# A change to a kernel

A Trainium2 kernel in raw Bass. Each change is traced through the code before it is run; then its result is given, and at the end why.

## The inputs

From the reference program:

~~~python
kernel_name = 'mk_xattn_ffn_d2_seqx_r8_e258b0'
~~~

The reference program's inputs, by name, type and shape:

~~~text
x: float32 [4, 256, 256]
ctx_1024: float32 [4, 256, 128]
fside_BxS2xS2_0: float32 [4, 256, 256]
L0_xattn_Wq: float32 [128, 128]
L0_xattn_bq: float32 [128]
L0_xattn_Wk: float32 [128, 128]
L0_xattn_bk: float32 [128]
L0_ffn_w_fc: float32 [1024, 256]
L0_ffn_w_proj: float32 [256, 1024]
L1_ffn_Wq: float32 [256, 512]
L1_ffn_keys: float32 [4, 128, 2, 64]
L1_ffn_e_down: float32 [2048, 256]
L1_ffn_e_up: float32 [2048, 256]
~~~

## The kernel

This version passes the check below. Parts that the changes do not touch are left out, as marked.

~~~python
from contextlib import ExitStack
import concourse.bass as bass
import numpy as np
from concourse import mybir
ALU = mybir.AluOpType
ACT = mybir.ActivationFunctionType
F32 = mybir.dt.float32
BF16 = mybir.dt.bfloat16
U32 = mybir.dt.uint32
AX = mybir.AxisListType
P = 128
MAGIC = 12582912.0
LN_EPS = 1e-5
SQ_EPS = 1e-6
SQ_MAX = 127.0
TB_BLOCK = 64
# ... lines 17 to 22 stand in the diff
    C = ctx_1024.shape[2]
    HID = w_fc.shape[0]
    H, NK, _, DK = keys.shape
    E = e_down.shape[0]
    K = 8
    NT = B * S // P
    TPB = S // P
    EROWS = E // NK
    NS = len(SHRINKS)
# ... lines 32 to 37 stand in the diff
            return ctx.enter_context(nc.sbuf_tensor(name, shape, dt))
        def sem(name):
            return ctx.enter_context(nc.semaphore(name))
        X = sb("X", [P, NT, D])
        CTX = sb("CTX", [P, NT, C])
        GUW = sb("GUW", [P, NT, D])
        ctxT = sb("ctxT", [P, B * S])
        XN = sb("XN", [P, NT, D])
        EU = sb("EU", [P, EROWS, D])
        EDT = sb("EDT", [P, 2, E])
        keysT = sb("keysT", [P, H, NK])
# ... lines 49 to 56 stand in the diff
        slot16 = sb("slot16", [P, 1])
        iota8 = sb("iota8", [P, 1, K])
        stats = sb("stats", [P, NT, 6])
        mv = sb("mv", [P, NT, 2])
        rstd = sb("rstd", [P, NT])
# ... lines 62 to 65 left out
        arena = sb("arena", [P, ARENA])
        def cut(at, n, dt=F32):
            v = arena[:, at:at + n]
            return v if dt == F32 else v.bitcast(dt)
        KI = 1024
        W = cut(0, 4 * KI)
        W1T = cut(4 * KI, 2 * KI).rearrange("p (k o) -> p k o", k=2)
# ... lines 73 to 89 stand in the diff
        xs = cut(0, 2 * KI).rearrange("p (n d) -> p n d", n=NT)
        ws = cut(2 * KI, 2 * KI).rearrange("p (n d) -> p n d", n=NT)
        xwq = cut(4 * KI, 2 * KI, BF16).rearrange("p (b w n d) -> p b w n d", b=B, w=2, n=2)
        xwT = cut(6 * KI, 2 * KI, BF16).rearrange("p (b w k t) -> p b w k t", b=B, w=2, k=2)
        hh = cut(8 * KI, 2 * KI).rearrange("p (n o) -> p n o", n=NT)
        wsb = cut(10 * KI, 1 * KI).rearrange("p (b o) -> p b o", b=B)
        sg = cut(11 * KI, 1 * KI).rearrange("p (n i) -> p n i", n=NT)
# ... lines 97 to 115 left out
        m_ws = sb("m_ws", [P, B, 2])
        m_w2 = sb("m_w2", [P, B])
# ... lines 118 to 129 left out
        nmax = sb("nmax", [P, NT])
        esum = sb("esum", [P, NT])
        rsum = sb("rsum", [P, NT])
# ... lines 133 to 135 left out
        fin = sb("fin", [P, H, K])
        pk = sb("pk", [P, H, K], U32)
        pab = sb("pab", [P, 2, H, K], U32)
        pabf = sb("pabf", [P, 2, H, K])
        isel = sb("isel", [P, 2, H, K])
        hi = sb("hi", [P, H, K])
        coef = sb("coef", [P, H, K])
# ... lines 143 to 149 stand in the diff
        s_const = sem("s_const")
        s_pool = sem("s_pool")
        s_dve = sem("s_dve")
# ... lines 153 to 165 stand in the diff
            sp.dma_start(W0[:, 0, :], wq0).then_inc(ld["w0"], 16)
            sp.dma_start(W0[:, 1, :], wk0).then_inc(ld["w0"], 16)
            sp.dma_start(bq[:, :], bq0.rearrange("(p o) -> p o", o=1)).then_inc(ld["b0"], 16)
            sp.dma_start(bk[:, :], bk0.rearrange("(p o) -> p o", o=1)).then_inc(ld["b0"], 16)
            sp.dma_start(X[:, :, :], x.rearrange("b (n p) d -> p (b n) d", p=P)).then_inc(ld["x"], 16)
            sp.dma_start(W[:, 0:2 * CH].rearrange("p (n d) -> p n d", d=D),
                         w_fc.rearrange("(n p) d -> p n d", p=P)).then_inc(ld["wfc"], 16)
            sp.dma_start(KY, keys.rearrange("h k a d -> k h (a d)")).then_inc(ld["keys"], 16)
            sp.dma_start(GUW[:, :, :], fside.rearrange("b (n p) d -> p (b n) d", p=P)).then_inc(ld["guw"], 16)
            sp.dma_start(W[:, 2 * CH:4 * CH].rearrange("p (n d) -> p n d", d=HID),
# ... lines 176 to 181 stand in the diff
                sp.wait_ge(s["d_y"], t + 1)
                sp.dma_start(ov[t], yo[:, t % 2, :]).then_inc(s[f"stored{t % 2}"], 16)
            for i in range(2):
                sp.wait_ge(s[f"stored{i}"], 16 * (NT // 2))
        @block.gpsimd
        def _(pool):
            n = [0]
            def link(ins):
                n[0] += 1
                ins.then_inc(s_pool, 1)
                pool.wait_ge(s_pool, n[0])
            link(pool.memset(ident[:, :], 0.0))
# ... lines 194 to 202 stand in the diff
            link(last)
            for q in range(4):
                link(pool.memset(slot16[32 * q:32 * q + 32, :], 16.0 * q))
            link(pool.iota(iota8[:, 0, :], pattern=[[1, K]], base=0, channel_multiplier=0,
                           allow_small_or_imprecise_dtypes=True))
            link(pool.memset(s_slack[:, :], 0.0))
            pool.memset(s_slack[:, :], 0.0).then_inc(s_const, 1)
            def square_hidden(i):
                m, half = i // 2, i % 2
# ... lines 212 to 227 stand in the diff
            pool.iota(iotaI, pattern=[[1, P], [0, 32]], base=0, channel_multiplier=0,
# ... lines 229 to 235 stand in the diff
                return last
            pe.wait_ge(s_const, 1)
            pe.wait_ge(ld["ctx"], 16)
            for i in range(2):
                for n in range(4):
                    last = pe.transpose(bank[1 + i][:, n * P:n * P + P], CTX[:, 4 * i + n, :], ident[:, :])
                last.then_inc(s["ctxT_t"], 1)
            pe.wait_ge(ld["w0"], 32)
# ... lines 244 to 327 stand in the diff
                        last = pe.matmul(bk2(4 + b)[:, n, :], h2T[:, k, at:at + P], W2T[:, k, :],
                                         start=(k == 0), stop=(k == HID // P - 1))
# ... lines 330 to 336 stand in the diff
                for k in range(2):
                    for r in range(2):
                        last = pe.matmul(bk2(4 + b)[:, r, k * P:k * P + P], ones[:, :], dg[:, b, k, r, :],
                                         start=True, stop=True)
                last.then_inc(s["c_bc_t"], 1)
            for b in range(B):
# ... lines 343 to 349 stand in the diff
                for n in range(2):
                    for k in range(2):
                        pe.matmul(bk2(b)[:, n, :], xwT[:, b, 0, k, n * P:n * P + P], xwT[:, b, 1, k, :],
                                  start=(k == 0), stop=(k == 1))
                pe.wait_ge(s["c_pre"], b + 1)
                for k in range(2):
                    last = pe.matmul(bank[4 + b][:, k * P:k * P + P], ones[:, :], dw[:, b, k, :],
# ... lines 357 to 369 left out
            for b in range(B):
                pe.wait_ge(s["c_quant2"], b + 1)
                qv = bank[b][:, 0:256].bitcast(BF16).rearrange("p (w n t) -> p w n t", w=2, n=2)
# ... lines 373 to 376 left out
            for b in range(B):
                pe.wait_ge(s["c_q2T_e"], b + 1)
                for n in range(2):
                    pe.matmul(bk2(b)[:, n, :], a2T[:, b, 0, n * P:n * P + P], a2T[:, b, 1, :], start=True, stop=True)
                pe.wait_ge(s["c_pre2"], b + 1)
                for k in range(2):
                    last = pe.matmul(bank[4 + b][:, k * P:k * P + P], ones[:, :], dw[:, b, k, :],
                                     start=True, stop=True)
                last.then_inc(s["c_y_t"], 1)
            def pre(b):
# ... lines 387 to 393 stand in the diff
                        pe.wait_ge(s["d_q_e"], 2 * b + 1)
                    for h in range(2):
                        for k in range(2):
                            c0 = (2 * i + h) * P
                            last = pe.matmul(bk2(6)[:, h, :], WQ1[:, k, c0:c0 + P], xT4[:, b % 2, k, :],
# ... lines 399 to 411 left out
            def experts(b, lo, hi_):
                for i in range(lo, hi_):
# ... lines 414 to 416 left out
                    for r in range(2):
                        for k in range(2):
                            at = (2 * i + r) * P
# ... lines 420 to 444 left out
            pe.wait_ge(ld["wq1"], 16)
            pe.wait_ge(ld["eu"], 16)
# ... lines 447 to 463 left out
        def _(act):
            act.wait_ge(s_const, 1)
            for i in range(2):
                act.wait_ge(s["ctxT_t"], i + 1)
# ... lines 468 to 507 stand in the diff
                    if c < 2:
                        at = c * 512 + i * 256
# ... lines 510 to 542 stand in the diff
            for b in range(B):
                act.wait_ge(s["c_ratio"], b + 1)
                act.activation(sm[:, b, 1, :], tmpa[:, b, :], ACT.Sqrt).then_inc(s["c_root"], 1)
            for b in range(B):
                act.wait_ge(s["c_pre"], b + 1)
                act.activation(xwq[:, b, 0], xs[:, 2 * b:2 * b + 2, :], ACT.Identity, bias=nmagic[:, 0:1])
                act.activation(xwq[:, b, 1], ws[:, 2 * b:2 * b + 2, :], ACT.Identity,
                               bias=nmagic[:, 0:1]).then_inc(s["c_quant"], 1)
# ... lines 551 to 554 left out
            for b in range(B):
                act.wait_ge(s["c_h_t"], b + 1)
                act.copy(wsb[:, b, :], bank[4 + b][:, 0:256]).then_inc(s["c_wsb"], 1)
# ... lines 558 to 564 left out
            for b in range(B):
                act.wait_ge(s["c_pre2"], b + 1)
                act.activation(a2q[:, b].rearrange("p w n i -> p (w n i)"), a2[:, b].rearrange("p w n i -> p (w n i)"),
                               ACT.Identity, bias=nmagic[:, 0:1]).then_inc(s["c_quant2"], 1)
# ... lines 569 to 572 left out
            for b in range(B):
                act.wait_ge(s["c_y_t"], b + 1)
                act.copy(wsb[:, b, :], bank[4 + b][:, 0:256]).then_inc(s["c_wsb2"], 1)
            for b in range(B):
                std(b, 2, "ln4")
            def queries(b):
                act.wait_ge(s["d_xT_t"], b + 1)
                act.copy(xT4[:, b % 2], bk2(6)).then_inc(s["d_xT_e"], 1)
                for i in range(2):
                    act.wait_ge(s["d_q_t"], 2 * b + i + 1)
                    act.copy(qT4[:, b % 2, 2 * i:2 * i + 2, :], bk2(6)).then_inc(s["d_q_e"], 1)
            def gate(b, lo, hi_):
                for i in range(lo, hi_):
# ... lines 586 to 589 left out
                    act.activation(G[:, b % 2, 2 * i:2 * i + 2, :], bk2(4 + i % 2), ACT.Silu).then_inc(s["d_g_e"], 1)
# ... lines 591 to 597 left out
        def _(dve):
            n = [0]
            def link(ins):
                n[0] += 1
                ins.then_inc(s_dve, 1)
                dve.wait_ge(s_dve, n[0])
            def ln_stats(b, nt, name):
                for t in range(nt * b, nt * b + nt):
                    ins = dve.bn_stats(stats[:, t, :], X[:, t, :])
                link(ins)
                for t in range(nt * b, nt * b + nt):
                    ins = dve.bn_aggr(mv[:, t, :], stats[:, t, :])
                ins.then_inc(s[name + "_var"], 1)
            def ln_apply(b, nt, name):
                if nt == NT:
                    dve.wait_ge(s[name + "_std"], 1)
                else:
                    dve.wait_ge(s[name + "_std"], b + 1)
                link(dve.reciprocal(rstd[:, nt * b:nt * b + nt], rstd[:, nt * b:nt * b + nt]))
                for t in range(nt * b, nt * b + nt):
                    ins = dve.tensor_scalar(XN[:, t, :], X[:, t, :], mv[:, t, 0:1], rstd[:, t:t + 1],
                                            ALU.subtract, ALU.mult)
                    if nt == NT and t % 2:
# ... lines 621 to 696 stand in the diff
                dve.tensor_tensor(xb, xb, bk2(4 + b), ALU.add).then_inc(s["x2"], 1)
                dve.wait_ge(s["x2"], b + 1)
                ln_stats(b, 2, "ln3")
            for b in range(B):
                ln_apply(b, 2, "ln3")
            for b in range(B):
                dve.wait_ge(s["c_xT_t"], b + 1)
# ... lines 704 to 707 left out
                dve.tensor_tensor(tmpa[:, b, :], tmpa[:, b, :], tmpb[:, b, :], ALU.mult).then_inc(s["c_ratio"], 1)
            for b in range(B):
# ... lines 710 to 712 left out
                for k in range(2):
                    for r in range(2):
                        ins = dve.tensor_scalar(dg[:, b, k, r, :], ident[:, :], sm[:, b, r, k:k + 1], None, ALU.mult)
                ins.then_inc(s["c_diag"], 1)
# ... lines 717 to 719 left out
            for b in range(B):
# ... lines 721 to 728 left out
                for w, v in enumerate((xs, ws)):
                    for i in range(2):
                        vt = v[:, 2 * b + i, :]
                        ins = dve.tensor_scalar(vt, vt, rin[:, b, 2 * w + i:2 * w + i + 1], SQ_MAX, ALU.mult, ALU.min)
# ... lines 733 to 738 left out
            for b in range(B):
                dve.wait_ge(s["c_wsb"], b + 1)
                for i in range(2):
                    ins = dve.scalar_tensor_tensor(hh[:, 2 * b + i, :], bk2(b)[:, i, :], rsc[:, b, i:i + 1],
                                                   wsb[:, b, :], ALU.mult, ALU.mult)
                ins.then_inc(s["c_h"], 1)
            for b in range(B):
                dve.wait_ge(s["c_silu"], b + 1)
                sl = slice(2 * b, 2 * b + 2)
                dve.tensor_tensor(av[:, sl, :], sg[:, sl, :], hh[:, sl, C:2 * C], ALU.mult).then_inc(s["c_a"], 1)
# ... lines 749 to 756 left out
            for b in range(B):
# ... lines 758 to 760 left out
                for r in range(2):
                    ins = dve.tensor_scalar(dg[:, b, 0, r, :], ident[:, :], sm2[:, b, r:r + 1], None, ALU.mult)
                ins.then_inc(s["c_diag2"], 1)
            for b in range(B):
# ... lines 765 to 772 left out
                for i in range(4):
                    ins = dve.tensor_scalar(a4[:, i, :], a4[:, i, :], rin2[:, b, i:i + 1], SQ_MAX, ALU.mult, ALU.min)
# ... lines 775 to 777 left out
                dve.tensor_scalar(a4, a4, -SQ_MAX, MAGIC, ALU.max, ALU.add).then_inc(s["c_pre2"], 1)
            for b in range(B):
                dve.wait_ge(s["c_wsb2"], b + 1)
                for i in range(2):
                    ins = dve.scalar_tensor_tensor(yy[:, 2 * b + i, :], bk2(b)[:, i, :], rsc2[:, b, i:i + 1],
                                                   wsb[:, b, :], ALU.mult, ALU.mult)
                link(ins)
                xb = X[:, 2 * b:2 * b + 2, :]
                dve.tensor_tensor(xb, xb, yy[:, 2 * b:2 * b + 2, :], ALU.add).then_inc(s["x3"], 1)
# ... lines 787 to 790 left out
            dve.wait_ge(s_const, 2)
            def route(t):
                dve.wait_ge(s["d_sim_t"], t + 1)
                for h in range(H):
                    for a in range(2):
                        ins = dve.max(s12[:, h, a, :], bank[a][:, h * NK:h * NK + NK])
                link(ins)
                for h in range(H):
                    for a in range(2):
                        ins = dve.max_index(i12[:, h, a, :], s12[:, h, a, :], bank[a][:, h * NK:h * NK + NK])
                ins.then_inc(s["d_simread"], 1)
# ... lines 802 to 842 left out
                ins.then_inc(s["d_onehot"], 1)
# ... lines 844 to 855 left out
            def result(t):
# ... lines 857 to 859 left out
                dve.tensor_tensor(yo[:, t % 2, :], X[:, t, :], bk2(7)[:, t % 2, :], ALU.add).then_inc(s["d_y"], 1)
# ... lines 861 to 883 left out
~~~

## The check

Each version is built for the chip and then run in the instruction-level simulator with its race detector on. The run must end, and the outputs must be finite and agree with the reference within bounds. A version can fail by a data race, a semaphore race, a deadlock, NaN or inf, wrong values, a read of memory that it has not written, or a refusal by the build. The simulator fills memory that was never written with NaN and refuses most reads of bytes that still belong to an earlier tile.

## Change 1, to the kernel above

~~~diff
--- before.py
+++ after.py
@@ -17,6 +17,9 @@
 TB_MAX = 15.0
 TB_FLOOR = 1e-8
 SHRINKS = [float(np.float32(s)) for s in np.linspace(0.4, 1.0, 16)]
+SHRINK_STEP = 0.04
+STEPS = [round(s / SHRINK_STEP) for s in SHRINKS]
+MAGIC_BF = 192.0
 NOT_BEST = 9.0
 def build(nc, x, ctx_1024, fside, wq0, bq0, wk0, bk0, w_fc, w_proj, wq1, keys, e_down, e_up, out):
     B, S, D = x.shape
@@ -32,6 +35,7 @@
     CH = 1024
     NBLK = CH // TB_BLOCK
     NCH = 2 * HID * D // P // CH
+    NU = NCH * NS
     ctx = ExitStack()
     with ctx:
         def sb(name, shape, dt=F32):
@@ -49,8 +53,9 @@
         WQ1 = sb("WQ1", [P, 2, H * 2 * DK])
         ident = sb("ident", [P, P])
         identb = sb("identb", [P, P], BF16)
+        nidentb = sb("nidentb", [P, P], BF16)
         ones = sb("ones", [P, P])
-        magic = sb("magic", [P, 1])
+        magic_bf = sb("magic_bf", [P, 1])
         nmagic = sb("nmagic", [P, 1])
         lneps = sb("lneps", [P, 1])
         stab = sb("stab", [P, 1, NS])
@@ -73,17 +78,22 @@
         W2T = cut(6 * KI, 2 * KI).rearrange("p (k o) -> p k o", k=HID // P)
         h2T = cut(8 * KI, 8 * KI).rearrange("p (k t) -> p k t", k=HID // P)
         xnT = cut(16 * KI, 2 * KI).rearrange("p (k t) -> p k t", k=2)
-        qu = cut(18 * KI, CH)
-        qy = cut(19 * KI, 2 * CH).rearrange("p (s n) -> p s n", s=2)
+        qu = cut(18 * KI, 2 * CH).rearrange("p (s n) -> p s n", s=2)
+        qy = cut(20 * KI, CH, BF16).rearrange("p (s n) -> p s n", s=2)
         qr = cut(21 * KI, CH, BF16).rearrange("p (s n) -> p s n", s=2)
         qd = cut(22 * KI, 2 * CH).rearrange("p (s n) -> p s n", s=2)
+        EUf = EU[:, :, :].rearrange("p e d -> p (e d)")
+        qp = EUf[:, 0:3 * CH].bitcast(BF16).rearrange("p (s c n) -> p s c n", s=2, c=3)
+        qf = EUf[:, 3 * CH:4 * CH].rearrange("p (s b n) -> p s b n", s=2, b=NBLK)
+        stepI = cut(31 * KI, CH, BF16).rearrange("p (j c) -> p j c", j=NS)
+        qt = cut(32 * KI, CH)
         ED = cut(24 * KI, 4 * KI).rearrange("p (e d) -> p e d", e=EROWS)
         KY = cut(28 * KI, 512).rearrange("p (h c) -> p h c", h=H)
         W0 = cut(28 * KI + 512, 512).rearrange("p (w c) -> p w c", w=4)
         hr = cut(29 * KI, 1024).rearrange("p (s n) -> p s n", s=2)
-        err = cut(30 * KI, NBLK * NS).rearrange("p (b j) -> p b j", b=NBLK)
-        errm = cut(30 * KI + 256, NBLK * NS).rearrange("p (b j) -> p b j", b=NBLK)
-        qs = cut(30 * KI + 512, 8 * NBLK).rearrange("p (s b) -> p s b", s=8)
+        err = cut(30 * KI, 2 * NBLK * NS).rearrange("p (s b j) -> p s b j", s=2, b=NBLK)
+        errm = cut(30 * KI + 512, NBLK * NS).rearrange("p (b j) -> p b j", b=NBLK)
+        qs = cut(30 * KI + 768, 10 * NBLK).rearrange("p (s b) -> p s b", s=10)
         qkT = cut(8 * KI, 2 * KI).rearrange("p (w t) -> p w t", w=2)
         att = cut(10 * KI, 2 * KI).rearrange("p (n m) -> p n m", n=NT)
         attT = cut(12 * KI, 2 * KI).rearrange("p (n m) -> p n m", n=NT)
@@ -143,7 +153,8 @@
         cres = sb("cres", [P, H, K])
         pack = sb("pack", [P, 5, H * K], BF16)
         packT = sb("packT", [P, 5, H * K], BF16)
-        bank = [ctx.enter_context(nc.psum_tensor(f"bank{i}", [P, 512], F32)) for i in range(8)]
+        pair = [ctx.enter_context(nc.psum_tensor(f"pair{i}", [P, 1024], F32)) for i in range(4)]
+        bank = [pair[i // 2][:, i % 2 * 512:i % 2 * 512 + 512] for i in range(8)]
         def bk2(i):
             return bank[i][:, :].rearrange("p (a n) -> p a n", a=2)
         ld = {n: sem("ld_" + n) for n in ("x", "ctx", "guw", "w0", "b0", "wfc", "wproj", "wq1", "keys", "ed", "eu")}
@@ -153,13 +164,15 @@
         s_act = sem("s_act")
         names = """w0T_t w0T_e ctxT_t ctxT_e keyT_t keyT_e qk_t qk_e energy_t negmax probs_exp probs xT_t xT_e
             attT_t attT_e attn_t x1 ln1_var ln1_std ln1 guwT_t guwT_e ln2_var ln2_std ln2 x2T_t x2T_e edT_t edT_e
-            scaled absolute rounded_y rounded diff squared wquant wT_t wT_e f1_t f1_e hsq f2_t x2
+            scaled absolute part1 rest1 part2 part3 y_act y_dve clipped diff squared folded reduced wquant wT_t wT_e f1_t f1_e hsq f2_t x2
             ln3_var ln3_std ln3 c_xT_t c_ratio c_root c_diag c_bc_t c_pre c_quant c_qT_t c_qT_e c_h_t c_wsb c_h
             c_silu c_a c_aT_t c_ratio2 c_root2 c_diag2 c_bc2_t c_pre2 c_quant2 c_q2T_t c_q2T_e c_y_t c_wsb2 x3
             ln4_var ln4_std ln4 d_xT_t d_xT_e d_q_t d_q_e d_sim_t d_simread d_g_t d_g_e d_onehot d_c_t d_c_e
             d_up_t d_y stored0 stored1""".split()
         s = {n: sem("s_" + n) for n in names}
         block = ctx.enter_context(nc.Block())
+        def on_act(g):
+            return 0 < g < NU and g % 2 == 1
         @block.sync
         def _(sp):
             sp.dma_start(CTX[:, :, :], ctx_1024.rearrange("b (n p) c -> p (b n) c", p=P)).then_inc(ld["ctx"], 16)
@@ -176,6 +189,7 @@
                          w_proj.rearrange("(n p) d -> p n d", p=P)).then_inc(ld["wproj"], 16)
             sp.dma_start(ED, e_down.rearrange("(n p) d -> p n d", p=P)).then_inc(ld["ed"], 16)
             sp.dma_start(WQ1[:, :, :], wq1.rearrange("(n p) c -> p n c", p=P)).then_inc(ld["wq1"], 16)
+            sp.wait_ge(s["reduced"], NU)
             sp.dma_start(EU[:, :, :], e_up.rearrange("(n p) d -> p n d", p=P)).then_inc(ld["eu"], 16)
             ov = out.rearrange("b (n p) d -> (b n) p d", p=P)
             for t in range(NT):
@@ -194,9 +208,10 @@
             link(pool.affine_select(out=ident[:, :], in_=ident[:, :], compare_op=ALU.not_equal, fill=1.0, base=0,
                                     pattern=[[-1, P]], channel_multiplier=1))
             pool.tensor_copy(identb[:, :], ident[:, :])
+            pool.tensor_scalar(nidentb[:, :], ident[:, :], -1.0, None, ALU.mult)
             pool.memset(ones[:, :], 1.0)
-            pool.memset(magic[:, :], MAGIC)
             pool.memset(nmagic[:, :], -MAGIC)
+            pool.memset(magic_bf[:, :], MAGIC_BF)
             pool.memset(lneps[:, :], LN_EPS)
             for j in range(NS):
                 last = pool.memset(stab[:, 0, j:j + 1], SHRINKS[j])
@@ -212,16 +227,25 @@
                 pool.wait_ge(s["f1_e"], i + 1)
                 pool.tensor_tensor(h2T[:, m, half * 512:half * 512 + 512], hr[:, i % 2, :], hr[:, i % 2, :],
                                    ALU.mult).then_inc(s["hsq"], 1)
-            for c in range(NCH):
-                for j in range(NS):
-                    g = c * NS + j
-                    pool.wait_ge(s["rounded_y"], g + 1)
-                    if g >= 2:
-                        pool.wait_ge(s["diff"], g - 1)
-                    pool.tensor_scalar(qr[:, j % 2, :], qy[:, j % 2, :], MAGIC + TB_MAX, MAGIC, ALU.min,
-                                       ALU.subtract).then_inc(s["rounded"], 1)
-                    if c in (1, 2) and 4 <= j < 12:
-                        square_hidden((c - 1) * 8 + j - 4)
+            def split(c):
+                pool.wait_ge(s["part1"], c + 1)
+                pool.tensor_tensor(qt, qu[:, c % 2, :], qp[:, c % 2, 0, :], ALU.subtract).then_inc(s["rest1"], 1)
+                pool.wait_ge(s["part2"], c + 1)
+                pool.tensor_tensor(qp[:, c % 2, 2, :], qt, qp[:, c % 2, 1, :], ALU.subtract
+                                   ).then_inc(s["part3"], 1)
+            split(0)
+            for g in range(NU):
+                pool.wait_ge(s["squared"], g + 1)
+                if g >= 2:
+                    pool.wait_ge(s["reduced"], g - 1)
+                sq = qd[:, g % 2, :].rearrange("p (b n) -> p b n", b=NBLK)
+                pool.tensor_tensor(qf[:, g % 2], sq[:, :, 0:32], sq[:, :, 32:64], ALU.add).then_inc(s["folded"], 1)
+                if g % NS == 8 and g // NS + 1 < NCH:
+                    split(g // NS + 1)
+                if 27 <= g < 35:
+                    square_hidden(g - 27)
+                if 43 <= g < 51:
+                    square_hidden(g - 35)
             pool.wait_ge(s["x3"], B)
             pool.iota(iotaJ, pattern=[[1, 64], [0, 32]], base=0, channel_multiplier=0,
                       allow_small_or_imprecise_dtypes=True)
@@ -229,7 +253,7 @@
                       allow_small_or_imprecise_dtypes=True).then_inc(s_const, 1)
         @block.tensor
         def _(pe):
-            def t4(dst, src, idn, name):
+            def t4(dst, src, idn):
                 for k in range(2):
                     for n in range(2):
                         last = pe.transpose(dst[:, k, n * P:n * P + P], src[:, n, k * P:k * P + P], idn)
@@ -244,84 +268,122 @@
             for w in range(2):
                 last = pe.transpose(bank[0][:, w * P:w * P + P], W0[:, w, :], ident[:, :])
             last.then_inc(s["w0T_t"], 1)
-            pe.wait_ge(s["w0T_e"], 1)
-            pe.wait_ge(s["ctxT_e"], 2)
-            for w in range(2):
-                for half in range(2):
-                    pe.matmul(bank[4 + 2 * w + half][:, :], W0[:, 2 + w, :], ctxT[:, half * 512:half * 512 + 512],
-                              start=True, stop=True).then_inc(s["qk_t"], 1)
             pe.wait_ge(ld["keys"], 16)
             for h in range(H):
                 last = pe.transpose(bank[3][:, h * P:h * P + P], KY[:, h, :], ident[:, :])
             last.then_inc(s["keyT_t"], 1)
+            pe.wait_ge(s["w0T_e"], 1)
+            pe.wait_ge(s["ctxT_e"], 2)
+            pe.wait_ge(s["keyT_e"], 1)
+            for w in range(2):
+                for half in range(2):
+                    pe.matmul(bank[2 * w + half][:, :], W0[:, 2 + w, :], ctxT[:, half * 512:half * 512 + 512],
+                              start=True, stop=True).then_inc(s["qk_t"], 1)
             pe.wait_ge(s["qk_e"], 4)
-            pe.wait_ge(s["keyT_e"], 1)
             for b in range(B):
                 for n in range(2):
                     at = b * S + n * P
                     last = pe.matmul(bk2(b)[:, n, :], qkT[:, 0, at:at + P], qkT[:, 1, b * S:b * S + S],
                                      start=True, stop=True)
                 last.then_inc(s["energy_t"], 1)
-            for b in range(B):
+            def x_transposed(b):
                 pe.wait_ge(s["ln1"], b + 1)
-                t4(bk2(4 + b), XN[:, 2 * b:2 * b + 2, :], ident[:, :], "").then_inc(s["xT_t"], 1)
-            for b in range(B):
+                pe.wait_ge(s["probs_exp"], b + 1)
+                t4(bk2(b), XN[:, 2 * b:2 * b + 2, :], ident[:, :]).then_inc(s["xT_t"], 1)
+            def probs_transposed(b):
                 pe.wait_ge(s["probs"], b + 1)
-                t4(bk2(b), att[:, 2 * b:2 * b + 2, :], ident[:, :], "").then_inc(s["attT_t"], 1)
-            for b in range(B):
                 pe.wait_ge(s["xT_e"], b + 1)
+                t4(bk2(b), att[:, 2 * b:2 * b + 2, :], ident[:, :]).then_inc(s["attT_t"], 1)
+            def attend(b):
                 pe.wait_ge(s["attT_e"], b + 1)
                 for n in range(2):
                     for k in range(2):
                         at = b * S + n * P
-                        last = pe.matmul(bk2(4 + b)[:, n, :], xnT[:, k, at:at + P], attT[:, 2 * b + k, :],
+                        last = pe.matmul(bk2(b)[:, n, :], xnT[:, k, at:at + P], attT[:, 2 * b + k, :],
                                          start=(k == 0), stop=(k == 1))
                 last.then_inc(s["attn_t"], 1)
-            pe.wait_ge(ld["guw"], 16)
-            for b in range(B):
-                t4(bk2(b), GUW[:, 2 * b:2 * b + 2, :], ident[:, :], "").then_inc(s["guwT_t"], 1)
-            for b in range(B):
+            def gate_weights_transposed(b):
+                pe.wait_ge(ld["guw"], 16)
                 pe.wait_ge(s["x1"], b + 1)
+                t4(bk2(b), GUW[:, 2 * b:2 * b + 2, :], ident[:, :]).then_inc(s["guwT_t"], 1)
+            def x1_transposed(b):
+                pe.wait_ge(s["guwT_e"], b + 1)
                 pe.wait_ge(s["ln2"], b + 1)
-                t4(bk2(4 + b), XN[:, 2 * b:2 * b + 2, :], ident[:, :], "").then_inc(s["x2T_t"], 1)
-            pe.wait_ge(ld["ed"], 16)
-            for i in range(EROWS // 2):
+                t4(bk2(b), XN[:, 2 * b:2 * b + 2, :], ident[:, :]).then_inc(s["x2T_t"], 1)
+            def e_down_transposed(i):
+                pe.wait_ge(ld["ed"], 16)
                 if i < 4:
-                    pe.wait_ge(s["guwT_e"], i + 1)
+                    pe.wait_ge(s["x2T_e"], i + 1)
                 else:
-                    pe.wait_ge(s["x2T_e"], i - 3)
-                t4(bk2(i), ED[:, 2 * i:2 * i + 2, :], ident[:, :], "").then_inc(s["edT_t"], 1)
-            def ffn1(i):
-                m, half = i // 2, i % 2
-                if i < 4:
-                    pe.wait_ge(s["edT_e"], 2 + i + 1)
-                else:
-                    pe.wait_ge(s["f1_e"], i - 3)
-                for k in range(2):
-                    last = pe.matmul(bank[2 + i % 4][:, :], W1T[:, k, m * P:m * P + P],
-                                     xnT[:, k, half * 512:half * 512 + 512], start=(k == 0), stop=(k == 1))
-                last.then_inc(s["f1_t"], 1)
-            for c in range(NCH):
+                    pe.wait_ge(s["edT_e"], i - 3)
+                t4(bk2(i % 4), ED[:, 2 * i:2 * i + 2, :], ident[:, :]).then_inc(s["edT_t"], 1)
+            def w_transposed(c):
                 pe.wait_ge(s["wquant"], c + 1)
+                pe.wait_ge(s["edT_e"], EROWS // 2)
                 for i in range(2):
-                    pe.wait_ge(s["edT_e"], 8)
                     if c:
                         pe.wait_ge(s["wT_e"], 2 * c - 1 + i)
                     if c < 2:
                         src = W[:, c * CH + i * 512:c * CH + i * 512 + 512].rearrange("p (n d) -> p n d", n=2)
-                        t4(bk2(i), src, ident[:, :], "").then_inc(s["wT_t"], 1)
+                        t4(bk2(i), src, ident[:, :]).then_inc(s["wT_t"], 1)
                     else:
                         for k in range(4):
                             at = c * CH + (4 * i + k) * P
                             last = pe.transpose(bank[i][:, k * P:k * P + P], W[:, at:at + P], ident[:, :])
                         last.then_inc(s["wT_t"], 1)
-                if c < 2:
-                    pe.wait_ge(s["wT_e"], 2 * c + 2)
-                    for i in range(8):
-                        ffn1(c * 8 + i)
+            def ffn1(i):
+                m, half = i // 2, i % 2
+                pe.wait_ge(s["wT_e"], 2 if i < 8 else 4)
+                if i >= 2:
+                    pe.wait_ge(s["f1_e"], i - 1)
+                for k in range(2):
+                    last = pe.matmul(bank[2 + i % 2], W1T[:, k, m * P:m * P + P],
+                                     xnT[:, k, half * 512:half * 512 + 512], start=(k == 0), stop=(k == 1))
+                last.then_inc(s["f1_t"], 1)
+            for g in range(NU):
+                c, j = g // NS, g % NS
+                pe.wait_ge(s["part3"], c + 1)
+                pe.wait_ge(s["clipped"], g + 1)
+                if g >= 2:
+                    pe.wait_ge(s["squared"], g - 1)
+                for half in range(2):
+                    cols = slice(half * 512, half * 512 + 512)
+                    pe.matmul(bank[4 + 2 * (g % 2) + half], stepI[:, j, :], qr[:, g % 2, cols], start=True, stop=False)
+                for part in range(3):
+                    for half in range(2):
+                        cols = slice(half * 512, half * 512 + 512)
+                        last = pe.matmul(bank[4 + 2 * (g % 2) + half], nidentb[:, :], qp[:, c % 2, part, cols],
+                                         start=False, stop=(part == 2))
+                last.then_inc(s["diff"], 1)
+                for b in range(B):
+                    if g == 3:
+                        x_transposed(b)
+                    if g == 6:
+                        probs_transposed(b)
+                    if g == 8:
+                        attend(b)
+                    if g == 11:
+                        gate_weights_transposed(b)
+                    if g == 14:
+                        x1_transposed(b)
+                    if g == 16:
+                        e_down_transposed(b)
+                    if g == 18:
+                        e_down_transposed(4 + b)
+                if g in (22, 38, 54):
+                    w_transposed((g - 22) // NS)
+                if 25 <= g < 33:
+                    ffn1(g - 25)
+                if 41 <= g < 49:
+                    ffn1(g - 33)
+            w_transposed(NCH - 1)
             pe.wait_ge(s["wT_e"], 8)
             pe.wait_ge(s["hsq"], 16)
             for b in range(B):
+                if b < 2:
+                    pe.wait_ge(s["squared"], NU - 1)
+                else:
+                    pe.wait_ge(s["squared"], NU)
                 for n in range(2):
                     at = b * S + n * P
                     for k in range(HID // P):
@@ -330,7 +392,7 @@
                 last.then_inc(s["f2_t"], 1)
             for b in range(B):
                 pe.wait_ge(s["ln3"], b + 1)
-                t4(bk2(b), XN[:, 2 * b:2 * b + 2, :], ident[:, :], "").then_inc(s["c_xT_t"], 1)
+                t4(bk2(b), XN[:, 2 * b:2 * b + 2, :], ident[:, :]).then_inc(s["c_xT_t"], 1)
             for b in range(B):
                 pe.wait_ge(s["c_diag"], b + 1)
                 pe.wait_ge(s["x2"], b + 1)
@@ -343,7 +405,7 @@
                 pe.wait_ge(s["c_quant"], b + 1)
                 qv = bank[b][:, :].bitcast(BF16).rearrange("p (w k t) -> p w k t", w=2, k=2)
                 for w in range(2):
-                    last = t4(qv[:, w], xwq[:, b, w], identb[:, :], "")
+                    last = t4(qv[:, w], xwq[:, b, w], identb[:, :])
                 last.then_inc(s["c_qT_t"], 1)
             for b in range(B):
                 pe.wait_ge(s["c_qT_e"], b + 1)
@@ -387,7 +449,7 @@
                 pe.wait_ge(s["ln4"], b + 1)
                 if b:
                     pe.wait_ge(s["d_q_e"], 2 * b)
-                t4(bk2(6), XN[:, 2 * b:2 * b + 2, :], ident[:, :], "").then_inc(s["d_xT_t"], 1)
+                t4(bk2(6), XN[:, 2 * b:2 * b + 2, :], ident[:, :]).then_inc(s["d_xT_t"], 1)
                 pe.wait_ge(s["d_xT_e"], b + 1)
                 for i in range(2):
                     if i:
@@ -468,40 +530,37 @@
                 act.copy(ctxT[:, i * 512:i * 512 + 512], bank[1 + i][:, :]).then_inc(s["ctxT_e"], 1)
             act.wait_ge(s["w0T_t"], 1)
             act.copy(W0[:, 2:4, :], bank[0][:, 0:2 * P].rearrange("p (w c) -> p w c", w=2)).then_inc(s["w0T_e"], 1)
+            act.wait_ge(s["keyT_t"], 1)
+            act.copy(keysT[:, :, :], bank[3].rearrange("p (h c) -> p h c", h=H)).then_inc(s["keyT_e"], 1)
             act.wait_ge(ld["b0"], 32)
             for w in range(2):
                 for half in range(2):
                     act.wait_ge(s["qk_t"], 2 * w + half + 1)
-                    act.activation(qkT[:, w, half * 512:half * 512 + 512], bank[4 + 2 * w + half][:, :], ACT.Identity,
+                    act.activation(qkT[:, w, half * 512:half * 512 + 512], bank[2 * w + half], ACT.Identity,
                                    bias=(bq, bk)[w][:, 0:1]).then_inc(s["qk_e"], 1)
-            act.wait_ge(s["keyT_t"], 1)
-            act.copy(keysT[:, :, :], bank[3][:, :].rearrange("p (h c) -> p h c", h=H)).then_inc(s["keyT_e"], 1)
             def std(b, n, name):
                 act.wait_ge(s[name + "_var"], b + 1)
                 act.activation(rstd[:, n * b:n * b + n], mv[:, n * b:n * b + n, 1], ACT.Sqrt,
                                bias=lneps[:, 0:1]).then_inc(s[name + "_std"], 1)
-            std(0, NT, "ln1")
-            for b in range(B):
+            def exponentials(b):
                 act.wait_ge(s["negmax"], b + 1)
                 for n in range(2):
                     last = act.activation(att[:, 2 * b + n, :], bk2(b)[:, n, :], ACT.Exp,
                                           bias=nmax[:, 2 * b + n:2 * b + n + 1],
                                           accum_out=esum[:, 2 * b + n:2 * b + n + 1])
                 last.then_inc(s["probs_exp"], 1)
-            for b in range(B):
+            def x_out(b):
                 act.wait_ge(s["xT_t"], b + 1)
-                act.copy(xnT[:, :, b * S:b * S + S], bk2(4 + b)).then_inc(s["xT_e"], 1)
-            for b in range(B):
+                act.copy(xnT[:, :, b * S:b * S + S], bk2(b)).then_inc(s["xT_e"], 1)
+            def probs_out(b):
                 act.wait_ge(s["attT_t"], b + 1)
                 act.copy(attT[:, 2 * b:2 * b + 2, :], bk2(b)).then_inc(s["attT_e"], 1)
-            for b in range(B):
-                std(b, 2, "ln2")
-            for b in range(B):
+            def x1_out(b):
                 act.wait_ge(s["x2T_t"], b + 1)
-                act.copy(xnT[:, :, b * S:b * S + S], bk2(4 + b)).then_inc(s["x2T_e"], 1)
-            for i in range(EROWS // 2):
+                act.copy(xnT[:, :, b * S:b * S + S], bk2(b)).then_inc(s["x2T_e"], 1)
+            def e_down_out(i):
                 act.wait_ge(s["edT_t"], i + 1)
-                act.copy(EDT[:, :, i * S:i * S + S], bk2(i)).then_inc(s["edT_e"], 1)
+                act.copy(EDT[:, :, i * S:i * S + S], bk2(i % 4)).then_inc(s["edT_e"], 1)
             def weights_out(c):
                 for i in range(2):
                     act.wait_ge(s["wT_t"], 2 * c + i + 1)
@@ -510,33 +569,56 @@
                         act.copy(W1T[:, :, at:at + 256], bk2(i)).then_inc(s["wT_e"], 1)
                     else:
                         act.copy(W2T[:, 4 * i:4 * i + 4, (c - 2) * P:(c - 1) * P],
-                                 bank[i][:, :].rearrange("p (k o) -> p k o", k=4)).then_inc(s["wT_e"], 1)
+                                 bank[i].rearrange("p (k o) -> p k o", k=4)).then_inc(s["wT_e"], 1)
             def relu(i):
                 act.wait_ge(s["f1_t"], i + 1)
                 if i >= 2:
                     act.wait_ge(s["hsq"], i - 1)
-                act.activation(hr[:, i % 2, :], bank[2 + i % 4][:, :], ACT.Relu).then_inc(s["f1_e"], 1)
-            for c in range(NCH):
+                act.activation(hr[:, i % 2, :], bank[2 + i % 2], ACT.Relu).then_inc(s["f1_e"], 1)
+            def parts(c):
                 act.wait_ge(s["scaled"], c + 1)
-                act.activation(qu, qu, ACT.Abs).then_inc(s["absolute"], 1)
+                act.activation(qu[:, c % 2, :], qu[:, c % 2, :], ACT.Abs).then_inc(s["absolute"], 1)
                 act.wait_ge(s["absolute"], c + 1)
-                def shift(j):
-                    g = c * NS + j
-                    if g >= 2:
-                        act.wait_ge(s["rounded"], g - 1)
-                    act.activation(qy[:, j % 2, :], qu, ACT.Identity, bias=magic[:, 0:1],
-                                   scale=float(np.float32(1.0) / np.float32(SHRINKS[j]))).then_inc(s["rounded_y"], 1)
-                shift(0)
-                for j in range(NS):
-                    if j + 1 < NS:
-                        shift(j + 1)
-                    g = c * NS + j
-                    act.wait_ge(s["diff"], g + 1)
-                    act.activation(qd[:, j % 2, :], qd[:, j % 2, :], ACT.Square).then_inc(s["squared"], 1)
-                    if c and j == 2:
-                        weights_out(c - 1)
-                    if c in (1, 2) and 4 <= j < 12:
-                        relu((c - 1) * 8 + j - 4)
+                act.copy(qp[:, c % 2, 0, :], qu[:, c % 2, :]).then_inc(s["part1"], 1)
+                act.wait_ge(s["rest1"], c + 1)
+                act.copy(qp[:, c % 2, 1, :], qt).then_inc(s["part2"], 1)
+            def scale_round(g):
+                if g >= 2:
+                    act.wait_ge(s["clipped"], g - 1)
+                act.activation(qy[:, g % 2, :], qu[:, g // NS % 2, :], ACT.Identity, bias=magic_bf[:, 0:1],
+                               scale=1.0 / STEPS[g % NS]).then_inc(s["y_act"], 1)
+            std(0, NT, "ln1")
+            parts(0)
+            for b in range(B):
+                exponentials(b)
+            for g in range(NU):
+                if on_act(g + 1):
+                    scale_round(g + 1)
+                act.wait_ge(s["diff"], g + 1)
+                if g >= 2:
+                    act.wait_ge(s["folded"], g - 1)
+                act.activation(qd[:, g % 2, :], pair[2 + g % 2][:, :], ACT.Square).then_inc(s["squared"], 1)
+                for b in range(B):
+                    if g == 3:
+                        x_out(b)
+                    if g == 6:
+                        probs_out(b)
+                    if g == 10:
+                        std(b, 2, "ln2")
+                    if g == 14:
+                        x1_out(b)
+                    if g == 16:
+                        e_down_out(b)
+                    if g == 18:
+                        e_down_out(4 + b)
+                if g % NS == 8 and g // NS + 1 < NCH:
+                    parts(g // NS + 1)
+                if g in (22, 38, 54):
+                    weights_out((g - 22) // NS)
+                if 26 <= g < 34:
+                    relu(g - 26)
+                if 42 <= g < 50:
+                    relu(g - 34)
             weights_out(NCH - 1)
             for b in range(B):
                 std(b, 2, "ln3")
@@ -621,76 +703,110 @@
                         ins.then_inc(s[name], 1)
                 if nt != NT:
                     ins.then_inc(s[name], 1)
-            dve.wait_ge(ld["x"], 16)
-            dve.wait_ge(s_const, 1)
-            ln_stats(0, NT, "ln1")
-            ln_apply(0, NT, "ln1")
-            for b in range(B):
-                dve.wait_ge(s["energy_t"], b + 1)
-                dve.tensor_reduce(nmax[:, 2 * b:2 * b + 2], bk2(b), AX.X, ALU.max, negate=True
-                                  ).then_inc(s["negmax"], 1)
-            for b in range(B):
-                dve.wait_ge(s["probs_exp"], b + 1)
-                link(dve.reciprocal(rsum[:, 2 * b:2 * b + 2], esum[:, 2 * b:2 * b + 2]))
-                for t in (2 * b, 2 * b + 1):
-                    ins = dve.tensor_scalar(att[:, t, :], att[:, t, :], rsum[:, t:t + 1], None, ALU.mult)
-                ins.then_inc(s["probs"], 1)
-            dve.wait_ge(s["ctxT_e"], 2)
-            dve.tensor_reduce(m_w2[:, :], ctxT[:, :].rearrange("p (b t) -> p b t", b=B), AX.X, ALU.max,
-                              apply_absolute_value=True)
-            for b in range(B):
-                dve.wait_ge(s["attn_t"], b + 1)
-                xb = X[:, 2 * b:2 * b + 2, :]
-                dve.tensor_tensor(xb, xb, bk2(4 + b), ALU.add).then_inc(s["x1"], 1)
-            for b in range(B):
-                dve.wait_ge(s["guwT_t"], b + 1)
-                dve.tensor_reduce(m_ws[:, b, :], bk2(b), AX.X, ALU.max, apply_absolute_value=True
-                                  ).then_inc(s["guwT_e"], 1)
-            dve.wait_ge(s["x1"], B)
-            for b in range(B):
-                ln_stats(b, 2, "ln2")
-            dve.wait_ge(s["xT_t"], B)
-            for b in range(B):
-                ln_apply(b, 2, "ln2")
-            amax, base, rbase, errmin, best, scale, rscale = (qs[:, i, :] for i in range(7))
+            base = qs[:, 0:2, :]
+            amax, rbase, errmin, best, scale, rscale = (qs[:, 2 + i, :] for i in range(6))
             def blocks(v):
                 return v.rearrange("p (b n) -> p b n", n=TB_BLOCK)
             def spread(v):
                 return v.unsqueeze(2).to_broadcast([P, NBLK, TB_BLOCK])
-            for c in range(NCH):
+            def prepare(c):
                 w = blocks(W[:, c * CH:c * CH + CH])
                 dve.wait_ge(ld["wfc"] if c < 2 else ld["wproj"], 16)
                 link(dve.tensor_reduce(amax, w, AX.X, ALU.max, apply_absolute_value=True))
-                link(dve.tensor_scalar(base, amax, TB_FLOOR, float(np.float32(1.0 / TB_MAX)), ALU.max, ALU.mult))
-                link(dve.reciprocal(rbase, base))
-                dve.tensor_tensor(blocks(qu), w, spread(rbase), ALU.mult).then_inc(s["scaled"], 1)
-                dve.wait_ge(s["scaled"], c + 1)
-                def reduce_err(j):
-                    dve.wait_ge(s["squared"], c * NS + j + 1)
-                    return dve.tensor_reduce(err[:, :, j], blocks(qd[:, j % 2, :]), AX.X, ALU.add)
-                for j in range(NS):
-                    g = c * NS + j
-                    dve.wait_ge(s["rounded"], g + 1)
-                    dve.scalar_tensor_tensor(qd[:, j % 2, :], qr[:, j % 2, :], SHRINKS[j], qu, ALU.mult, ALU.subtract
-                                             ).then_inc(s["diff"], 1)
-                    if j:
-                        link(reduce_err(j - 1))
-                link(reduce_err(NS - 1))
-                link(dve.tensor_reduce(errmin, err, AX.X, ALU.min))
-                link(dve.tensor_tensor(errm, err, errmin.unsqueeze(2).to_broadcast([P, NBLK, NS]), ALU.is_gt))
+                link(dve.tensor_scalar(base[:, c % 2, :], amax, TB_FLOOR, float(np.float32(1.0 / TB_MAX)),
+                                       ALU.max, ALU.mult))
+                link(dve.reciprocal(rbase, base[:, c % 2, :]))
+                link(dve.tensor_scalar(rbase, rbase, 1.0 / SHRINK_STEP, None, ALU.mult))
+                dve.tensor_tensor(blocks(qu[:, c % 2, :]), w, spread(rbase), ALU.mult).then_inc(s["scaled"], 1)
+            def quantise(c):
+                w = blocks(W[:, c * CH:c * CH + CH])
+                e = err[:, c % 2]
+                dve.wait_ge(s["reduced"], (c + 1) * NS)
+                link(dve.tensor_reduce(errmin, e, AX.X, ALU.min))
+                link(dve.tensor_tensor(errm, e, errmin.unsqueeze(2).to_broadcast([P, NBLK, NS]), ALU.is_gt))
                 link(dve.scalar_tensor_tensor(errm, errm, NOT_BEST, stab[:, :, :].to_broadcast([P, NBLK, NS]),
                                               ALU.mult, ALU.max))
                 link(dve.tensor_reduce(best, errm, AX.X, ALU.min))
-                link(dve.tensor_tensor(scale, base, best, ALU.mult))
+                link(dve.tensor_tensor(scale, base[:, c % 2, :], best, ALU.mult))
                 link(dve.reciprocal(rscale, scale))
-                t = blocks(qd[:, 0, :])
+                t = blocks(qt)
+                if c + 1 < NCH:
+                    dve.wait_ge(s["part3"], c + 2)
                 link(dve.tensor_tensor(t, w, spread(rscale), ALU.mult))
-                link(dve.tensor_scalar(qd[:, 0, :], qd[:, 0, :], TB_MAX, -TB_MAX, ALU.min, ALU.max))
-                link(dve.tensor_scalar(qd[:, 0, :], qd[:, 0, :], MAGIC, MAGIC, ALU.add, ALU.subtract))
+                link(dve.tensor_scalar(qt, qt, TB_MAX, -TB_MAX, ALU.min, ALU.max))
+                link(dve.tensor_scalar(qt, qt, MAGIC, MAGIC, ALU.add, ALU.subtract))
                 link(dve.tensor_tensor(t, t, spread(scale), ALU.mult))
                 link(dve.tensor_tensor(t, t, w, ALU.subtract))
                 dve.tensor_tensor(w, w, t, ALU.add).then_inc(s["wquant"], 1)
-                dve.wait_ge(s["wquant"], c + 1)
+            def scale_round(g):
+                dve.wait_ge(s["absolute"], g // NS + 1)
+                if g >= 2:
+                    dve.wait_ge(s["clipped"], g - 1)
+                dve.tensor_scalar(qy[:, g % 2, :], qu[:, g // NS % 2, :], 1.0 / STEPS[g % NS], MAGIC_BF,
+                                  ALU.mult, ALU.add).then_inc(s["y_dve"], 1)
+            def clip(g):
+                ys = [u for u in range(g + 1) if on_act(u) == on_act(g)]
+                dve.wait_ge(s["y_act" if on_act(g) else "y_dve"], len(ys))
+                if g >= 2:
+                    dve.wait_ge(s["diff"], g - 1)
+                dve.tensor_scalar(qr[:, g % 2, :], qy[:, g % 2, :], MAGIC_BF + TB_MAX, MAGIC_BF, ALU.min,
+                                  ALU.subtract).then_inc(s["clipped"], 1)
+            def sum_error(g):
+                dve.wait_ge(s["folded"], g + 1)
+                dve.tensor_reduce(err[:, g // NS % 2, :, g % NS], qf[:, g % 2], AX.X, ALU.add
+                                  ).then_inc(s["reduced"], 1)
+            dve.wait_ge(s_const, 1)
+            for j in range(NS):
+                dve.tensor_scalar(stepI[:, j, :], ident[:, :], float(STEPS[j]), None, ALU.mult)
+            dve.wait_ge(ld["x"], 16)
+            ln_stats(0, NT, "ln1")
+            prepare(0)
+            ln_apply(0, NT, "ln1")
+            for b in range(B):
+                dve.wait_ge(s["energy_t"], b + 1)
+                dve.tensor_reduce(nmax[:, 2 * b:2 * b + 2], bk2(b), AX.X, ALU.max, negate=True
+                                  ).then_inc(s["negmax"], 1)
+            scale_round(0)
+            for g in range(NU):
+                if g + 1 < NU and not on_act(g + 1):
+                    scale_round(g + 1)
+                clip(g)
+                if g >= 3:
+                    sum_error(g - 3)
+                if g == 3:
+                    for b in range(B):
+                        dve.wait_ge(s["probs_exp"], b + 1)
+                        link(dve.reciprocal(rsum[:, 2 * b:2 * b + 2], esum[:, 2 * b:2 * b + 2]))
+                        for t in (2 * b, 2 * b + 1):
+                            ins = dve.tensor_scalar(att[:, t, :], att[:, t, :], rsum[:, t:t + 1], None, ALU.mult)
+                        ins.then_inc(s["probs"], 1)
+                if g == 5:
+                    dve.wait_ge(s["ctxT_e"], 2)
+                    dve.tensor_reduce(m_w2[:, :], ctxT[:, :].rearrange("p (b t) -> p b t", b=B), AX.X, ALU.max,
+                                      apply_absolute_value=True)
+                if g == 9:
+                    for b in range(B):
+                        dve.wait_ge(s["attn_t"], b + 1)
+                        xb = X[:, 2 * b:2 * b + 2, :]
+                        dve.tensor_tensor(xb, xb, bk2(b), ALU.add).then_inc(s["x1"], 1)
+                    dve.wait_ge(s["x1"], B)
+                    for b in range(B):
+                        ln_stats(b, 2, "ln2")
+                if g == 12:
+                    for b in range(B):
+                        dve.wait_ge(s["guwT_t"], b + 1)
+                        dve.tensor_reduce(m_ws[:, b, :], bk2(b), AX.X, ALU.max, apply_absolute_value=True
+                                          ).then_inc(s["guwT_e"], 1)
+                    dve.wait_ge(s["xT_t"], B)
+                    for b in range(B):
+                        ln_apply(b, 2, "ln2")
+                if g % NS == 6 and g // NS + 1 < NCH:
+                    prepare(g // NS + 1)
+                if g % NS == 3 and g >= NS:
+                    quantise(g // NS - 1)
+            for g in range(NU - 3, NU):
+                sum_error(g)
+            quantise(NCH - 1)
             for b in range(B):
                 dve.wait_ge(s["f2_t"], b + 1)
                 xb = X[:, 2 * b:2 * b + 2, :]
~~~

### Trace

1. Hunks in order.
- Constants: `SHRINK_STEP`, `STEPS`, `MAGIC_BF`, `NU = NCH * NS`.
- `magic` goes; `nidentb` and `magic_bf` come.
- Arena: `qu` gets two slots at 18K, `qy` is bf16 at 20K, `qp` and `qf` lie in `EU`, `stepI` at 31K, `qt` at 32K; `err` and `qs` are resized.
- PSUM: four `pair` tensors, with `bank` as slices of them.
- Semaphores: `part1`, `rest1`, `part2`, `part3`, `y_act`, `y_dve`, `clipped`, `folded`, `reduced`.
- SP: the `EU` load waits on `reduced`.
- Pool: `split`, a fold per unit, and `square_hidden` moved.
- PE: attention moves to banks 0-3 and the error matmuls take banks 4-7.
- ACT: squares from PSUM, with side jobs per `g`.
- DVE: `prepare`, `quantise`, `scale_round`, `clip`, `sum_error`.

2. Shapes. `KY` and the e_down view give EROWS*D = 4096 floats, so `EU` has 4096 floats per partition. `qp` takes 3*1024 floats = 6144 bf16 = 2*3*1024. `qf` takes 1024 = 2*16*32. `err` is 512 floats, `errm` 256 ends at 768, and `qs` 160 ends at 928, below 1024. `qs` slots 0-1 are `base` and 2-7 the six names. `stepI` is 16*128 bf16 = 1024 floats. `qt` ends at 33K floats; ARENA is set in lines left out, so that bound cannot be tested. `nidentb` adds only 256 bytes.

3. Numerics. `STEPS` runs 10..25. `qu` is |w|/(0.04*base), at most 375, so y is at most 37.5+192 = 229.5, inside 128..256, where bf16 spacing is 1. Rounding to bf16 therefore gives integers. `clip` yields at most 15, exact in bf16. Is the difference exact enough? `stepI` supplies step*q, and three bf16 parts carry 24 bits of u with `nidentb` negating. Errors are scaled by 1/0.0016 for every j, so the argmin holds. A value within about 1e-5 of a half may round the other way, but both choices then have nearly equal error. The final weights are still rounded with fp32 `MAGIC`.

4. Operand rules. The matmuls are bf16 by bf16 into fp32 PSUM, 512 columns each. Both halves open with `start=True` in different banks, and the parts follow with `start=False`; no group shares a bank. ACT reads `pair[2 + g % 2]`, 1024 columns over two banks; the Trainium skill's errata page says one instruction may read several PSUM banks. Pool operands (`qd`, `qf`, `qu`, `qp`, `qt`) are all SBUF.

5. Startup order. PE now transposes keys into bank 3 before waiting `w0T_e`; ACT copies bank 3 before the qk work. The qk matmuls use banks 0-3 after `w0T_e`, `ctxT_e` 2 and `keyT_e`, so each old reader is done. DVE: ln1 stats, `prepare(0)`, `ln_apply` waiting ln1_std. ACT: std, then `parts(0)` waiting `scaled`, then `rest1` from Pool `split(0)`, whose `part1` is already given. Exponentials then wait `negmax`, which DVE gives without needing more of ACT. No cycle.

6. Is `stepI` ready for PE? DVE writes it after `s_const` 1. PE waits `clipped` 1, a later DVE instruction, with linked waits and further DVE instructions between. Covered.

7. Unit pipeline, g=0,1,2. DVE `scale_round(0)` gives y_dve 1 and `clip(0)` waits 1. ACT at g=0 does `scale_round(1)`, y_act 1, then waits diff 1. DVE at g=1 writes `qy[0]` for unit 2 after clipped 1; `clip(1)` waits y_act 1. At g=2 `clip(2)` waits y_dve 2 and diff 1. ACT `scale_round(3)` waits clipped 2, so unit 1 has left `qy[1]`. PE unit 2 waits squared 1, freeing banks 4-5. ACT square 2 waits folded 1, freeing `qd[0]`. Pool fold 2 waits reduced 1, freeing `qf[0]`.

8. Deadlock in steady state? Pool fold g needs reduced g-1, which is `sum_error(g-2)` at DVE iteration g+1. There `clip(g+1)` needs diff g, that is units through g-1, and y of g+1, which ACT issues before square g if odd. `sum_error(g-3)` at iteration g needs folded g-2. All point backward. Last trip g=63: `on_act(64)` is false; DVE guards g+1<NU; the tail sums units 61..63, reduced reaches 64.

9. Chunk boundary. `prepare(1)` runs at g=6, ACT `parts(1)` at g=8, Pool `split(1)` at g=8 after squared 9, which ACT gives before `parts`. DVE `scale_round(16)` at g=15 waits absolute 2. For slot reuse take `prepare(2)` at g=22, overwriting `qu[0]`. The ACT readers of chunk 0 are covered by y_act waits in `clip`; Pool's read is covered by `part3` 2 in `quantise(0)` at g=19. `qp[0]` is rewritten by ACT at g=24 after diff 25, so chunk 0's PE reads are over.

10. Is `qt` shared safely? `quantise(0)` at g=19 waits `part3` 2, so `split(1)` is finished. `split(2)` waits `part1` 3, which follows `scaled` 3 from `prepare(2)`, after `quantise(0)` on DVE. At the end, `quantise(3)` has no `part3` wait, but `quantise(2)` already waited 4. `err` slots alternate; sums 0..15 are in before g=19, and `reduced` 16 is awaited.

11. Banks 0-3, order of use:
- `energy`, negmax, exp, then `x_transposed` at g=3 waits `probs_exp`.
- `probs_transposed` at 6 waits `xT_e` and `probs` (DVE g=3).
- `attend` at 8 waits `attT_e`; DVE adds at 9.
- gate weights at 11 wait `x1`; DVE reads at 12.
- `x1_transposed` at 14 waits `guwT_e` and ln2; ln2_std comes from ACT g=10 after the ln2 stats of DVE g=9.
- e_down at 16 waits `x2T_e`, at 18 waits `edT_e` i-3.

Every bank has its reader waited for. `XN` is rewritten at g=12 after `xT_t` 4.

12. FFN. `w_transposed(0)` at 22 needs wquant 1, from DVE g=19. `ffn1(0)` at 25 waits wT_e 2, from ACT g=22. `ffn1(2)` at 27 waits f1_e 1, from ACT g=26. `relu(2)` at 28 waits hsq 1, from Pool g=27, whose fold needs squared 28 (already given) and reduced 26 (`sum_error(25)` at DVE 28, not dependent on relu). The second set: PE 41, ACT 42, Pool 43, indexes 8 in all three; wT_e 4 comes from ACT 38. Counts reach 16. `h2T` overlays `att` and `attT`, dead after g=8.

13. Tail. `w_transposed(3)` waits wquant 4. f2 in banks 4-5 waits squared 63, whose last even unit is 62; banks 6-7 wait 64. The `EU` load waits reduced 64, which follows fold, square and diff of every unit, so both `qp` and `qf` are dead. The output stores come later on SP, so nothing before depends on them.

14. Removed names. `magic`, `rounded`, `rounded_y` have no printed user left; the remaining ACT biases use `nmagic` and `lneps`. `bank[i]` as an AP takes slicing, `rearrange` and `bitcast` in the same forms that `cut` applies to the arena.

15. Weighing. No fault was met. The riskiest new access is `qt`, shared by Pool, ACT and DVE; `dve.wait_ge(s["part3"], c + 2)` together with `part1` after `scaled` closes it. What remains is ARENA, unseen, and rare near-ties in the shrink choice. The forecast is that the version passes.

Verdict before the run: it passes the check (chance of passing: 80 in 100).

### Result

The version passed the check.

## Why change 1 passed

A near version failed with a data race:

~~~text
RaceCondition: Single-core race (core 0)
WRITE(arena) without proper synchronization with prior op READ(arena) which is DVE instruction #52, but this WRITE is only synchronized with DVE instructions through #51.
Prior Instruction I-3568 : DVE TensorScalarPtr wait:S[s_y_dve]>=1 out=[dt.bfloat16@arena_set+43008:[[67584, 128], [1, 1024]]] in=[dt.bfloat16@arena_set+40960:[[67584, 128], [1, 1024]], 207, 192] op0=AluOpType.min reverse0=False op1=AluOpType.subtract reverse1=False apply_transpose=False is_tensor_scalar_addr=False is_scalar_tensor_tensor=False is_tensor_tensor_scan=False negate_second_output=False  update:S[s_clipped]++1
[cut]
~~~

From that version to this one:

~~~diff
--- before.py
+++ after.py
@@ -741,4 +741,6 @@
             def scale_round(g):
                 dve.wait_ge(s["absolute"], g // NS + 1)
+                if g >= 2:
+                    dve.wait_ge(s["clipped"], g - 1)
                 dve.tensor_scalar(qy[:, g % 2, :], qu[:, g // NS % 2, :], 1.0 / STEPS[g % NS], MAGIC_BF,
                                   ALU.mult, ALU.add).then_inc(s["y_dve"], 1)
~~~

The tightest place is slot reuse of `qy` on DVE. In the unit loop, `clip(0)` reads `qy` slot 0. At `g` = 1 the next DVE call is `scale_round(2)`, which writes slot 0 again, because unit 1 is scaled on ACT. In this version `dve.wait_ge(s["clipped"], g - 1)` makes that write wait for `clipped` 1, which `clip(0)` increments on completion.

The near version lacks exactly those two lines and keeps only the wait on `absolute`, which says nothing about `clip(0)`. Its message names DVE instruction #52 as the unfinished reader, with the write synchronized only through #51. That reader waits `S[s_y_dve]>=1`, updates `s_clipped` and uses 207 and 192. Its input offset 40960 in bf16 elements is 20480 floats, the start of `qy`, so it is `clip(0)`. The writer is not printed; it is likely `scale_round(2)`.

The deciding rule comes from the message: an overwrite must be ordered after the earlier read's completion, even on one engine. The Trainium skill's VectorE page measures same-engine read after write. ACT's `scale_round` carries the same wait for the odd slot.

The trace in hindsight. The forecast was right. Step 7 decided it: it orders the write of `qy[0]` for unit 2 "after clipped 1", the wait that the near version lacks, though it does not quote the line, and step 15 ranks `qt` as riskier. Step 2 is false in "`KY` and the e_down view give EROWS*D = 4096 floats": `KY` is `cut(28 * KI, 512)`, 512 floats; the 4096 comes from `ED`, `cut(24 * KI, 4 * KI)`, alone. Step 14 is false in "the remaining ACT biases use `nmagic` and `lneps`": the printed ACT code also uses `magic_bf`, `bq`, `bk` and `nmax` as biases, though none of them is a removed name. Step 2 also left the arena bound open because ARENA is left out. The near message prints a row of 67584 bf16 elements, which is 33792 floats or 33K, exactly where `qt` ends. The pass settles, for the test's inputs, the near-tie doubt of steps 3 and 15.

To carry over. When a double-buffered slot is written and read by the same engine, check that each rewrite is ordered after the completion of the earlier reader of that slot, as `scale_round` does with its wait on `clipped`, and do not rely on issue order.
